# A change to a kernel

A Trainium2 kernel in raw Bass. Each change is traced through the code before it is run; then its result is given, and at the end why.

## The inputs

From the reference program:

~~~python
kernel_name = 'mk_decoder_postln_d1_seqx_r4_c6f8db'
~~~

The reference program's inputs, by name, type and shape:

~~~text
x: float32 [1, 2048, 256]
ctx_1024: float32 [1, 1601, 256]
L0_attn_Wq: float32 [256, 1024]
L0_attn_Wkv: float32 [256, 2048]
L0_attn_Wout: float32 [1024, 256]
L0_attn_b_out: float32 [256]
L0_attn_pos_emb: float32 [64, 64]
L0_xattn_Wq: float32 [256, 256]
L0_xattn_bq: float32 [256]
L0_xattn_Wk: float32 [256, 256]
L0_xattn_bk: float32 [256]
L0_xattn_Wv: float32 [256, 256]
L0_xattn_bv: float32 [256]
L0_xattn_Wo: float32 [256, 256]
L0_xattn_bo: float32 [256]
L0_ffn_U1: float32 [256, 64]
L0_ffn_V1: float32 [64, 1024]
L0_ffn_b1: float32 [1024]
L0_ffn_U2: float32 [1024, 64]
L0_ffn_V2: float32 [64, 256]
L0_ffn_b2: float32 [256]
~~~

## The kernel

This version passes the check below. Parts that the changes do not touch are left out, as marked.

~~~python
import concourse.bass as bass
from concourse import mybir
from contextlib import ExitStack
F32 = mybir.dt.float32
F32R = mybir.dt.float32r
I16 = mybir.dt.int16
I32 = mybir.dt.int32
ALU = mybir.AluOpType
ACT = mybir.ActivationFunctionType
AX = mybir.AxisListType
N, D = 2048, 256
H, C, T = 16, 64, 64
P = 128
# ... lines 14 to 69 left out
def load_early(eng, A, loaded):
    c, parts = A["ctx_1024"][0], early_parts(A)
    eng.dma_start(parts["cx"][:, 0:MT - 1, :],
                  c[0:(MT - 1) * P, :].rearrange("(t p) d -> p t d", p=P)).then_inc(loaded, 16)
    eng.dma_start(parts["cx"][0:MR, MT - 1, :], c[(MT - 1) * P:M, :]).then_inc(loaded, 16)
    eng.dma_start(parts["Wk2"], A["L0_xattn_Wk"].rearrange("(c p) n -> p c n", p=P)).then_inc(loaded, 16)
    eng.dma_start(A["Wq2"][:, :, :], A["L0_xattn_Wq"].rearrange("(c p) n -> p c n", p=P)).then_inc(loaded, 16)
    for k in range(DC):
        eng.dma_start(parts["bk"][:, k:k + 1],
                      A["L0_xattn_bk"][k * P:(k + 1) * P].rearrange("(p a) -> p a", a=1)).then_inc(loaded, 16)
        eng.dma_start(A["bq"][:, k:k + 1],
                      A["L0_xattn_bq"][k * P:(k + 1) * P].rearrange("(p a) -> p a", a=1)).then_inc(loaded, 16)
def attention(nc, A):
    x, Wq, Wkv, pos = A["x"], A["L0_attn_Wq"], A["L0_attn_Wkv"], A["L0_attn_pos_emb"]
    ident, attn, furthest_all, started, waited = A["ident"], A["attn"], A["furthest_all"], A["ident_ready"], A["waited"]
    with ExitStack() as ctx:
# ... lines 86 to 89 left out
        def sem(name):
            return ctx.enter_context(nc.semaphore(name))
# ... lines 92 to 112 left out
        cut = sb("cut", [P, 2, W])
# ... lines 114 to 601 left out
        def _(dve):
# ... lines 603 to 670 left out
            def half_max(g, u, half):
                dve.wait_ge(bank_full, g * 4 + (u * 2 + half + 1))
                cols = slice(HALF, TAIL + 1) if half else slice(0, HALF)
                nc.vector.tensor_reduce(mx[:, u, half:half + 1], Sc[:, cols], AX.X, ALU.max).then_inc(dve_unit, 1)
# ... lines 675 to 678 left out
            def bias(g, u):
                dve.wait_ge(dve_unit, g * 2 * UNIT + (u * UNIT + UNIT))
                nc.vector.tensor_reduce(nbias[:, u:u + 1], mx[:, u, 0:3], AX.X, ALU.max,
                                        negate=True).then_inc(bias_ready, 1)
            def add_halves(g):
                dve.wait_ge(exp_done, g * 4 + 4)
                nc.vector.tensor_reduce(rowsum[:, :], sums[:, :, :], AX.X, ALU.add).then_inc(summed, 1)
# ... lines 686 to 740 left out
def general_attention(nc, A):
    x, Wq, Wkv, pos = A["x"], A["L0_attn_Wq"], A["L0_attn_Wkv"], A["L0_attn_pos_emb"]
    ident, attn, furthest_all, waited = A["ident"], A["attn"], A["furthest_all"], A["waited"]
    with ExitStack() as ctx:
# ... lines 745 to 748 left out
        def sem(name):
            return ctx.enter_context(nc.semaphore("all_" + name))
# ... lines 751 to 758 left out
        qT = sb("qT", [C, N])
# ... lines 760 to 811 left out
        def _(sp):
            with sp.If(needed(sp) > 0):
# ... lines 814 to 821 left out
                with sp.Fori(0, H) as h:
                    wait_apart(sp, slot_full, h * HEAD + X_SLOTS, waited)
                    for dst, src, lo in ((wq, Wq, 0), (wk, Wkv, 0), (wv, Wkv, H * C)):
                        sp.dma_start(dst[:, :, :], src[:, bass.ds(h * C + lo, C)]
# ... lines 826 to 830 left out
        def _(act):
            with act.If(needed(act) > 0):
                def empty(n, par, dst, src, **kw):
                    act.wait_ge(slot_full, n + 1)
                    nc.scalar.activation(dst, src, ACT.Copy, **kw).then_inc(slot_out, 1)
# ... lines 836 to 840 left out
                with act.Fori(0, H) as h:
                    base = h * HEAD + X_SLOTS
                    for b in range(N // BANK):
                        empty(base + b, b % 2, qT[:, b * BANK:(b + 1) * BANK], ring[b % 2][0:C, :],
# ... lines 845 to 850 left out
                    with act.Fori(0, NT) as t:
                        u = h * NT + t
                        act.wait_ge(slot_out, h * HEAD + t * 4 + (X_SLOTS + PROJ))
                        nc.scalar.activation(q_now[:, :], qT[:, bass.ds(t * P, P)], ACT.Copy).then_inc(q_ready, 1)
# ... lines 855 to 925 left out
        def _(dve):
            nc.vector.tensor_reduce(satrow[:, :], furthest_all[:, :], AX.X, ALU.max).then_inc(sat_done, 1)
            dve.wait_ge(sat_turned, 1)
            nc.vector.tensor_reduce(satone[:, :], out[0:1, 0:P], AX.X, ALU.max).then_inc(sat_done, 1)
            dve.wait_ge(sat_done, 2)
            nc.vector.tensor_scalar(flag[:, :], satone[:, :], SATURATED, None, ALU.is_gt).then_inc(flag_ready, 1)
            with dve.If(needed(dve) > 0):
# ... lines 933 to 940 left out
                with dve.Fori(0, H) as h:
                    with dve.Fori(0, NT) as t:
# ... lines 943 to 966 left out
                            wait_apart(dve, pieced, at + 2, piece_waited)
                        nc.vector.tensor_tensor(enc[:, :], Sc[:, :], enc[:, :], ALU.add).then_inc(stepped, 1)
                        after(u, 6)
                        nc.vector.tensor_reduce(nbias[:, :], enc[:, :], AX.X, ALU.max, negate=True)\
                            .then_inc(bias_ready, 1)
                        wait_apart(dve, out_full, u + 1, waited)
                        nc.vector.reciprocal(rsum[:, :], out[:, C:VW]).then_inc(rsum_done, 1)
                        wait_apart(dve, rsum_done, u + 1, waited)
                        nc.vector.tensor_scalar(attn[:, t, bass.ds(h * C, C)], out[:, 0:C], rsum[:, 0:1],
                                                None, ALU.mult).then_inc(out_read, 1)
def cross_and_ffn(nc, A, out):
    with ExitStack() as ctx:
        def sb(name, shape, dt=F32):
            return ctx.enter_context(nc.sbuf_tensor(name, shape, dt))
        def pb(name, shape, dt=F32):
            return ctx.enter_context(nc.psum_tensor(name, shape, dt))
        def sem(name):
            return ctx.enter_context(nc.semaphore(name))
        ident, attn, started, waited = A["ident"], A["attn"], A["ident_ready"], A["waited"]
        KI = H * C // P
        R, FF = A["L0_ffn_U1"].shape[1], A["L0_ffn_V1"].shape[1]
        FC = FF // P
        EPS = 1e-5
        Wout = sb("Wout", [P, KI, D])
        Wq2, bq = A["Wq2"], A["bq"]
        WqT = sb("WqT", [P, DC, D])
        WqR = sb("WqR", [P, DC, D])
        WkT = sb("WkT", [P, DC, D])
        Wqk = sb("Wqk", [P, DC, D])
        bqk = sb("bqk", [P, DC])
        Wv2 = sb("Wv2", [P, DC, D])
        Wo2 = sb("Wo2", [P, DC, D])
        U1 = sb("U1", [P, DC, R])
        V1 = sb("V1", [P, FF // 2])
        b1 = sb("b1", [P, FC])
        U2 = sb("U2", [P, FC, R])
        V2 = sb("V2", [P, D])
        WvT = sb("WvT", [P, DC, D])
        Wvo = sb("Wvo", [P, DC, D])
        bvT = sb("bvT", [P, DC, P])
        bvo = sb("bvo", [P, D])
        b_out = sb("b_out", [P, D])
        bv = sb("bv", [P, D])
        bo = sb("bo", [P, D])
        b2 = sb("b2", [P, D])
        early = early_parts(A)
        cx, Wk2, bk = early["cx"], early["Wk2"], early["bk"]
        cxT = sb("cxT", [P, DC, M])
        K2T = sb("K2T", [P, DC, M])
        Vx = sb("Vx", [P, MT, D + 1])
        at = sb("at", [P, KI * P])
        atT = sb("atT", [P, KI, P])
        xin = sb("xin", [P, D])
        xb = sb("xb", [P, D])
        y1 = sb("y1", [P, D])
        y2 = sb("y2", [P, D])
        y3 = sb("y3", [P, D])
        x1 = sb("x1", [P, D])
        x1q = sb("x1q", [P, D])
        x1b = sb("x1b", [P, 2, D])
        x1T = sb("x1T", [P, DC, P])
        pr = sb("pr", [P, M])
        prT = sb("prT", [P, MT, P])
        x2 = sb("x2", [P, D])
        x2b = sb("x2b", [P, D])
        x2T = sb("x2T", [P, DC, P])
        pT = sb("pT", [P, P])
        hT = sb("hT", [P, FC, P])
        qT = sb("qT", [P, P])
        res = sb("res", [P, D])
        st6 = sb("st6", [P, 3, 6])
        mv = sb("mv", [P, 3, 2])
        ve = sb("ve", [P, 3])
        rstd = sb("rstd", [P, 3])
        half = sb("half", [P, 1])
        mx = sb("mx2", [P, 4])
        nbias = sb("nbias2", [P, 1])
        rs = sb("rs2", [P, 1])
        Sc = pb("Sc2", [P, 4 * BANK])
        ring = [pb(f"ring2{i}", [P, BANK]) for i in range(2)]
# ... lines 1047 to 1053 stand in the diff
        const2 = sem("const2")
        slot_full = sem("slot_full2")
        slot_out = sem("slot_out2")
        misc_full = sem("misc_full")
        misc_read = sem("misc_read")
        s_full = sem("s_full")
        maxed = sem("maxed")
        bias_ready = sem("bias_ready2")
        exp_done = sem("exp_done2")
        acc_full = sem("acc_full")
        rs_done = sem("rs_done")
        y2_done = sem("y2_done")
        xb_done = sem("xb_done")
        stat_done = sem("stat_done")
        var_done = sem("var_done")
        eps_done = sem("eps_done")
        rstd_done = sem("rstd_done")
        x1_done = sem("x1_done")
        x1q_done = sem("x1q_done")
        ones_in = sem("ones_in")
        keyed = sem("keyed")
        x2_done = sem("x2_done")
        res_done = sem("res_done")
        x1b_done = sem("x1b_done")
# ... lines 1078 to 1085 stand in the diff
            return {name: k for k, name in enumerate(n for n, s in order if s in stages)}
        def stages_of(t):
            if isinstance(t, int):
                return "X" if t < 0 else "XY" if t == 0 else "YZ" if t == NT - 1 else "XYZ"
            return "XYZ"
        VSLOTS = [(0, 1), (1, 1)] + [(2 * k, 2) for k in range(1, MT // 2)] + [(MT - 1, 1)]
        FUSED = 4 * len(MB) + 4
        FIRST_TILE = FUSED + 4
        CTX_SLOTS = FIRST_TILE + len(VSLOTS)
        def bank_of(base, k):
            return (base + k) % 2 if isinstance(base, int) else k % 2
        def at_iteration(order, t, before):
            n = {s: len([1 for _, q in order if q == s]) for s in "XYZ"}
            if isinstance(t, int) and t <= 0:
                return before + (n["X"] if t == 0 else 0)
            return before + 2 * n["X"] + n["Y"] + (n["X"] + n["Y"] + n["Z"]) * (t - 1)
        def end_of(order, before):
            n = {s: len([1 for _, q in order if q == s]) for s in "XYZ"}
            return at_iteration(order, NT - 1, before) + n["Y"] + n["Z"]
# ... lines 1105 to 1112 stand in the diff
                sp.dma_start(V1[rows, :], A["L0_ffn_V1"][:, i * FF // 2:(i + 1) * FF // 2]).then_inc(loaded, 16)
                sp.dma_start(V2[rows, :], A["L0_ffn_V2"]).then_inc(loaded, 16)
# ... lines 1115 to 1121 stand in the diff
            def load(t):
                sp.dma_start(at[:, :], attn[:, t, :]).then_inc(at_in, 16)
                sp.dma_start(xin[:, :], A["x"][0, bass.ds(t * P, P), :]).then_inc(xin_in, 16)
            def store(t):
                wait_apart(sp, res_done, t + 1, waited)
                sp.dma_start(out[0, bass.ds(t * P, P), :], res[:, :]).then_inc(stored, 16)
            load(0)
            def reload(t):
                a1 = numbered(ORDER, stages_of(t))["atT1"]
                first = isinstance(t, int) and t < 0
                base = FIRST_TILE if first else at_iteration(ORDER, t, CTX_SLOTS)
                wait_apart(sp, slot_full, base + a1 + 1, waited)
                wait_apart(sp, xb_done, t + 2, waited)
                load(t + 2)
            reload(-1)
            reload(0)
            with sp.Fori(1, NT - 2) as t:
                reload(t)
                store(t - 1)
            store(NT - 3)
            store(NT - 2)
            store(NT - 1)
            sp.wait_ge(stored, NT * 16)
        @block.gpsimd
        def _(pool):
            nc.gpsimd.memset(half[:, :], -0.5).then_inc(const2, 1)
            pool.wait_ge(const2, 1)
            nc.gpsimd.memset(Vx[:, :, D:D + 1], 1.0).then_inc(const2, 1)
            pool.wait_ge(const2, 2)
            pool.wait_ge(loaded, LOADS * 16)
            pool.wait_ge(slot_out, FUSED + 4)
            nc.gpsimd.tensor_tensor(bo[:, :], bo[:, :], bvo[:, :], ALU.add).then_inc(const2, 1)
            pool.wait_ge(const2, 3)
            def inverse_deviation(k, norm):
                wait_apart(pool, var_done, k + 1, waited)
                nc.gpsimd.tensor_scalar(ve[:, norm:norm + 1], mv[:, norm, 1:2], EPS, 1.0,
                                        ALU.add, ALU.mult).then_inc(eps_done, 1)
                pool.wait_ge(eps_done, k + 1)
                nc.gpsimd.tensor_tensor(rstd[:, norm:norm + 1], ve[:, norm:norm + 1], half[:, :],
                                        ALU.pow).then_inc(rstd_done, 1)
            def input_residual(t):
                pool.wait_ge(xin_in, t * 16 + 16)
                if not (isinstance(t, int) and t == 0):
                    pool.wait_ge(misc_read, at_iteration(MISC, t - 2, 0)
                                 + numbered(MISC, stages_of(t - 2))["Wout"] + 1)
                nc.gpsimd.tensor_tensor(xb[:, :], xin[:, :], b_out[:, :], ALU.add).then_inc(xb_done, 1)
            def body(t, X=True, Z=True):
                s = numbered(NORM, ("X" if X else "") + ("Z" if Z else ""))
                base = at_iteration(NORM, t, 0)
                if Z:
                    inverse_deviation(base + s["x2"], 1)
                    pool.wait_ge(x2_done, t)
                    nc.gpsimd.tensor_tensor(x2b[:, :], x2[:, :], b2[:, :], ALU.add).then_inc(x2b_done, 1)
                if X:
                    input_residual(t + 1)
                    inverse_deviation(base + s["x1"], 0)
                    pool.wait_ge(x1_done, t + 2)
                    nc.gpsimd.tensor_tensor(x1b[:, (t + 1) % 2, :], x1[:, :], bo[:, :], ALU.add)\
                        .then_inc(x1b_done, 1)
                if Z:
                    inverse_deviation(base + s["x3"], 2)
            body(-1, Z=False)
            body(0, Z=False)
            with pool.Fori(1, NT - 1) as t:
                body(t)
            body(NT - 1, X=False)
            base = end_of(NORM, 0)
            inverse_deviation(base, 1)
            pool.wait_ge(x2_done, NT)
            nc.gpsimd.tensor_tensor(x2b[:, :], x2[:, :], b2[:, :], ALU.add).then_inc(x2b_done, 1)
            inverse_deviation(base + 1, 2)
        @block.scalar
        def _(act):
            act.wait_ge(const2, 2)
            act.wait_ge(ctx_in, EARLY * 16)
            def empty(n, dst, src, func=ACT.Copy, par=None, **kw):
                act.wait_ge(slot_full, n + 1)
                nc.scalar.activation(dst, src(ring[par]), func, **kw).then_inc(slot_out, 1)
            def square(r):
                return r[:, :].rearrange("p (c n) -> p c n", n=D)
            empty(0, WqT[:, :, :], square, par=0)
            empty(1, WkT[:, :, :], square, par=1)
            n = 2
            for c in range(DC):
                for lo, w in MB:
                    empty(n, cxT[:, c, lo:lo + w], lambda r: r[:, 0:w], par=n % 2)
                    n += 1
                if c == 0:
                    empty(n, Wqk[:, :, :], square, par=n % 2)
                    empty(n + 1, bqk[:, :], lambda r: r[:, 0:DC], par=(n + 1) % 2)
                    n += 2
            for c in range(DC):
                for lo, w in MB:
                    empty(n, K2T[:, c, lo:lo + w], lambda r: r[:, 0:w], ACT.Identity, par=n % 2,
                          bias=bqk[:, c:c + 1])
                    n += 1
            empty(n, WvT[:, :, :], lambda r: r[:, :].rearrange("p (c n) -> p c n", n=D), par=n % 2)
            empty(n + 1, bvT[:, :, :], lambda r: r[:, 0:DC * P].rearrange("p (c n) -> p c n", n=P), par=(n + 1) % 2)
            empty(n + 2, Wvo[:, :, :], lambda r: r[:, :].rearrange("p (c n) -> p c n", n=D), par=n % 2)
            empty(n + 3, bvo[:, :], lambda r: r[:, 0:D], par=(n + 1) % 2)
            n += 4
            def body(t, stages, entry=True, rest=True):
                s = numbered(ORDER, stages)
                base = at_iteration(ORDER, t, CTX_SLOTS) if stages != "Z" else end_of(ORDER, CTX_SLOTS)
                if not rest:
                    base = FIRST_TILE
                def out_of(name, dst, src, func=ACT.Copy, **kw):
                    empty(base + s[name], dst, src, func, par=bank_of(base, s[name]), **kw)
                def chunks(r):
                    return r[:, 0:DC * P].rearrange("p (c q) -> p c q", q=P)
                def quad(r):
                    return r[:, :].rearrange("p (c q) -> p c q", q=P)
                if "X" in stages and entry:
                    for j in range(2):
                        out_of(f"atT{j}", atT[:, 4 * j:4 * j + 4, :], quad)
                if "Y" in stages:
                    act.wait_ge(bias_ready, t + 1)
                    nc.scalar.activation(pr[:, :], Sc[:, 0:M], ACT.Exp, bias=nbias[:, 0:1]).then_inc(exp_done, 1)
                if "Z" in stages:
                    out_of("x2T", x2T[:, :, :], chunks)
                if "Y" in stages:
                    for j in range(2):
                        out_of(f"prT{j}", prT[:, 4 * j:4 * j + 4, :], quad)
                if "Z" in stages:
                    out_of("pT", pT[:, :], lambda r: r[:, 0:P])
                if "Y" in stages:
                    out_of("prT2", prT[:, 8:12, :], quad)
                    out_of("prT3", prT[0:MR, 12, :], lambda r: r[0:MR, 0:P])
                if "Z" in stages:
                    for i in range(2):
                        k = s[f"h{i}"]
                        act.wait_ge(slot_full, base + k + 1)
                        for j in range(4):
                            f = 4 * i + j
                            last = nc.scalar.activation(hT[:, f, :], ring[bank_of(base, k)][:, j * P:(j + 1) * P],
                                                        ACT.Gelu_apprx_tanh, bias=b1[:, f:f + 1])
# ... lines 1258 to 1267 stand in the diff
            for lo, k in VSLOTS:
                rows = MR if lo + k == MT else P
                empty(n, Vx[0:rows, lo:lo + k, 0:D],
                      lambda r: r[0:rows, 0:k * D].rearrange("p (t d) -> p t d", d=D), par=n % 2)
                n += 1
            body(-1, "X", entry=False)
            body(0, "XY")
            with act.Fori(1, NT - 1) as t:
                body(t, "XYZ")
            body(NT - 1, "YZ")
            body(NT, "Z")
        @block.tensor
        def _(pe):
            pe.wait_ge(ctx_in, EARLY * 16)
            def done(last):
                last.then_inc(slot_full, 1)
            for n, W in enumerate((Wq2, Wk2)):
                for e in range(DC):
                    for c in range(DC):
                        last = nc.tensor.transpose(ring[n][:, e * D + c * P:e * D + (c + 1) * P],
                                                   W[:, c, e * P:(e + 1) * P], ident[:, :])
                done(last)
            n = 2
            for c in range(DC):
                for b, (lo, w) in enumerate(MB):
                    pe.wait_ge(slot_out, n - 1)
                    for j in range((w + P - 1) // P):
                        rows = min(P, w - j * P)
                        last = nc.tensor.transpose(ring[n % 2][:, j * P:j * P + rows],
                                                   cx[0:rows, 4 * b + j, c * P:(c + 1) * P], ident[0:rows, 0:rows])
                    done(last)
                    n += 1
                if c == 0:
                    pe.wait_ge(keyed, DC + 1)
                    pe.wait_ge(slot_out, n - 1)
                    for k in range(DC):
                        for e in range(DC):
                            last = nc.tensor.matmul(ring[n % 2][:, k * D:(k + 1) * D], WkT[:, e, k * P:(k + 1) * P],
                                                    WqR[:, e, :], start=e == 0, stop=e == DC - 1)
                    done(last)
                    pe.wait_ge(slot_out, n)
                    for k in range(DC):
                        for e in range(DC):
                            last = nc.tensor.matmul(ring[(n + 1) % 2][:, k:k + 1], WqR[:, e, k * P:(k + 1) * P],
                                                    bk[:, e:e + 1], start=e == 0, stop=e == DC - 1)
                    done(last)
                    n += 2
            pe.wait_ge(slot_out, n)
            for c in range(DC):
                for lo, w in MB:
                    pe.wait_ge(slot_out, n - 1)
                    for k in range(DC):
                        last = nc.tensor.matmul(ring[n % 2][:, 0:w], Wqk[:, k, c * P:(c + 1) * P],
# ... lines 1321 to 1327 stand in the diff
                    last = nc.tensor.transpose(ring[n % 2][:, e * D + c * P:e * D + (c + 1) * P],
                                               Wv2[:, c, e * P:(e + 1) * P], ident[:, :])
            done(last)
            pe.wait_ge(slot_out, n)
            for e in range(DC):
                last = nc.tensor.transpose(ring[(n + 1) % 2][:, e * P:(e + 1) * P], bv[:, e * P:(e + 1) * P],
                                           ident[:, :])
            done(last)
            pe.wait_ge(slot_out, n + 1)
            for c in range(DC):
                for e in range(DC):
                    last = nc.tensor.matmul(ring[n % 2][:, c * D:(c + 1) * D], WvT[:, e, c * P:(c + 1) * P],
                                            Wo2[:, e, :], start=e == 0, stop=e == DC - 1)
            done(last)
            pe.wait_ge(slot_out, n + 2)
            for e in range(DC):
                last = nc.tensor.matmul(ring[(n + 1) % 2][:, 0:D], bvT[:, e, :], Wo2[:, e, :],
                                        start=e == 0, stop=e == DC - 1)
            done(last)
            n += 4
            def body(t, stages, entry=True, rest=True):
                s = numbered(ORDER, stages)
                base = at_iteration(ORDER, t, CTX_SLOTS) if stages != "Z" else end_of(ORDER, CTX_SLOTS)
                if not rest:
                    base = FIRST_TILE
                m = numbered(MISC, stages)
                mbase = at_iteration(MISC, t, 0) if stages != "Z" else end_of(MISC, 0)
                def slot(name):
                    pe.wait_ge(slot_out, base + s[name] - 1)
                    return ring[bank_of(base, s[name])]
                def into_misc(name):
                    if isinstance(mbase, int) and mbase + m[name] == 0:
                        return
                    pe.wait_ge(misc_read, mbase + m[name])
                def filled(name):
                    pe.wait_ge(slot_out, base + s[name] + 1)
                def two_transposes(name, src):
                    r = slot(name)
                    for c in range(DC):
                        last = nc.tensor.transpose(r[:, c * P:(c + 1) * P], src[:, c * P:(c + 1) * P], ident[:, :])
                    done(last)
                def scores(b):
                    lo, w = MB[b]
                    for c in range(DC):
                        last = nc.tensor.matmul(Sc[:, lo:lo + w], x1T[:, c, :], K2T[:, c, lo:lo + w],
                                                start=c == 0, stop=c == DC - 1)
                    last.then_inc(s_full, 1)
                def four_transposes(name, src, first, count=4, last_rows=P):
                    r = slot(name)
                    for j in range(count):
                        lo = (first + j) * P
                        w = last_rows if j == count - 1 else P
                        last = nc.tensor.transpose(r[0:w, j * P:(j + 1) * P], src[:, lo:lo + w], ident[:, :])
                    done(last)
                X, Y, Z = (q in stages for q in "XYZ")
                if Y:
                    if not (isinstance(t, int) and t == 0):
                        pe.wait_ge(exp_done, t)
                    pe.wait_ge(slot_out, base)
                    scores(0)
                if Y:
                    scores(1)
                if X and entry:
                    pe.wait_ge(at_in, t * 16 + 32)
                    for j in range(2):
                        four_transposes(f"atT{j}", at, 4 * j)
                if Y:
                    scores(2)
                    scores(3)
                if X and entry:
                    filled("atT1")
                    into_misc("Wout")
                    for k in range(KI):
                        last = nc.tensor.matmul(misc[:, 0:D], atT[:, k, :], Wout[:, k, :],
                                                start=k == 0, stop=k == KI - 1)
                    last.then_inc(misc_full, 1)
                if Z:
                    pe.wait_ge(x2_done, t)
                    two_transposes("x2T", x2)
                if Y:
                    pe.wait_ge(exp_done, t + 1)
                    four_transposes("prT0", pr, 0)
                    four_transposes("prT1", pr, 4)
                if Z:
                    r = slot("pT")
                    filled("x2T")
                    for c in range(DC):
                        for i in range(2):
                            last = nc.tensor.matmul(r[i * R:(i + 1) * R, 0:P], U1[:, c, :], x2T[:, c, :],
                                                    start=c == 0, stop=c == DC - 1)
                    done(last)
                if Y:
                    four_transposes("prT2", pr, 8)
                    four_transposes("prT3", pr, 12, 1, MR)
                def weighted(tiles):
                    for k in tiles:
                        rows = MR if k == MT - 1 else P
                        last = nc.tensor.matmul(acc[:, 0:D + 1], prT[0:rows, k, :], Vx[0:rows, k, :],
                                                start=k == 0, stop=k == MT - 1)
                    return last
                if Y:
                    filled("prT1")
                    if not (isinstance(t, int) and t == 0):
                        pe.wait_ge(y2_done, t)
                    weighted(range(8))
                if Z:
                    filled("pT")
                    r = [slot(f"h{i}") for i in range(2)]
                    for j in range(4):
                        for i in range(2):
                            rows = slice(i * R, (i + 1) * R)
                            last = nc.tensor.matmul(r[i][:, j * P:(j + 1) * P], V1[rows, j * P:(j + 1) * P],
                                                    pT[rows, :], start=True, stop=True)
                    last.then_inc(slot_full, 2)
                if Y:
                    filled("prT3")
# ... lines 1444 to 1452 stand in the diff
                    for j in range(FC // 2):
                        for i in range(2):
                            f = i * FC // 2 + j
# ... lines 1456 to 1467 stand in the diff
                pe.wait_ge(slot_out, n - 1)
                for j in range(m):
                    rows = MR if lo + j == MT - 1 else P
                    at0 = (lo + j) * P
                    for k in range(DC):
                        last = nc.tensor.matmul(ring[n % 2][0:rows, j * D:(j + 1) * D], cxT[:, k, at0:at0 + rows],
                                                Wvo[:, k, :], start=k == 0, stop=k == DC - 1)
                done(last)
                n += 1
            assert n == CTX_SLOTS + 2
            body(-1, "X", entry=False)
            body(0, "XY")
            with pe.Fori(1, NT - 1) as t:
                body(t, "XYZ")
            body(NT - 1, "YZ")
            body(NT, "Z")
        @block.vector
        def _(dve):
            def summed_up(mk, y, residual):
                dve.wait_ge(misc_full, mk + 1)
                nc.vector.tensor_tensor(y[:, :], misc[:, 0:D], residual, ALU.add).then_inc(misc_read, 1)
                dve.wait_ge(misc_read, mk + 1)
            def moments(k, which, y):
                nc.vector.bn_stats(st6[:, which, :], y[:, :]).then_inc(stat_done, 1)
                wait_apart(dve, stat_done, k + 1, waited)
                nc.vector.bn_aggr(mv[:, which, :], st6[:, which, :]).then_inc(var_done, 1)
            def scaled(k, which, y, dst, signal, width=D):
                dve.wait_ge(rstd_done, k + 1)
                nc.vector.tensor_scalar(dst[:, 0:width], y[:, 0:width], mv[:, which, 0:1], rstd[:, which:which + 1],
                                        ALU.subtract, ALU.mult).then_inc(signal, 1)
            def body(t, stages):
                X, Y, Z = (q in stages for q in "XYZ")
                s = numbered(NORM, stages)
                last_z = stages == "Z"
                base = end_of(NORM, 0) if last_z else at_iteration(NORM, t, 0)
                m = numbered(MISC, stages)
                mbase = end_of(MISC, 0) if last_z else at_iteration(MISC, t, 0)
                if Z:
                    dve.wait_ge(y2_done, t)
                    moments(base + s["x2"], 1, y2)
                if Y:
                    dve.wait_ge(s_full, t * 4 + 1)
                    bank_max(0)
                if Z:
                    scaled(base + s["x2"], 1, y2, x2, x2_done)
                if Y:
                    for b in range(1, 4):
                        dve.wait_ge(s_full, t * 4 + (b + 1))
                        bank_max(b)
                    dve.wait_ge(maxed, t * 4 + 4)
                    nc.vector.tensor_reduce(nbias[:, 0:1], mx[:, :], AX.X, ALU.max, negate=True)\
                        .then_inc(bias_ready, 1)
                if X:
                    dve.wait_ge(xb_done, t + 2)
                    summed_up(mbase + m["Wout"], y1, xb[:, :])
                    moments(base + s["x1"], 0, y1)
                    if not (isinstance(t, int) and t < 0):
                        dve.wait_ge(x1b_done, t + 1)
                    scaled(base + s["x1"], 0, y1, x1q, x1q_done, D - 1)
                    scaled(base + s["x1"], 0, y1, x1, x1_done)
                if Y:
                    dve.wait_ge(acc_full, t + 1)
                    nc.vector.reciprocal(rs[:, :], acc[:, D:D + 1]).then_inc(rs_done, 1)
                    dve.wait_ge(rs_done, t + 1)
                    dve.wait_ge(x1b_done, t + 1)
                    nc.vector.scalar_tensor_tensor(y2[:, :], acc[:, 0:D], rs[:, 0:1], x1b[:, t % 2, :],
                                                   ALU.mult, ALU.add).then_inc(y2_done, 1)
                if Z:
                    dve.wait_ge(x2b_done, t)
                    summed_up(mbase + m["V2"], y3, x2b[:, :])
                    moments(base + s["x3"], 2, y3)
                    if not (isinstance(t, int) and t == 1):
                        dve.wait_ge(stored, (t - 1) * 16)
                    scaled(base + s["x3"], 2, y3, res, res_done)
            def bank_max(b):
                lo, w = MB[b]
                nc.vector.tensor_reduce(mx[:, b:b + 1], Sc[:, lo:lo + w], AX.X, ALU.max).then_inc(maxed, 1)
            nc.vector.memset(x1q[:, D - 1:D], 1.0).then_inc(ones_in, 1)
            dve.wait_ge(ctx_in, EARLY * 16)
            dve.wait_ge(slot_out, 1)
# ... lines 1548 to 1551 left out
            dve.wait_ge(loaded, LOADS * 16)
            body(-1, "X")
# ... lines 1554 to 1558 left out
            body(NT, "Z")
# ... lines 1560 to 1583 left out
_INS = ["x", "ctx_1024", "L0_attn_Wq", "L0_attn_Wkv", "L0_attn_Wout", "L0_attn_b_out", "L0_attn_pos_emb",
        "L0_xattn_Wq", "L0_xattn_bq", "L0_xattn_Wk", "L0_xattn_bk", "L0_xattn_Wv", "L0_xattn_bv", "L0_xattn_Wo",
        "L0_xattn_bo", "L0_ffn_U1", "L0_ffn_V1", "L0_ffn_b1", "L0_ffn_U2", "L0_ffn_V2", "L0_ffn_b2"]
# ... lines 1587 to 1601 left out
~~~

## The check

Each version is built for the chip and then run in the instruction-level simulator with its race detector on. The run must end, and the outputs must be finite and agree with the reference within bounds. A version can fail by a data race, a semaphore race, a deadlock, NaN or inf, wrong values, a read of memory that it has not written, or a refusal by the build. The simulator fills memory that was never written with NaN and refuses most reads of bytes that still belong to an earlier tile.

## Change 1, to the kernel above

~~~diff
--- before.py
+++ after.py
@@ -1047,7 +1047,8 @@
         acc = pb("acc", [P, BANK])
         misc = pb("misc", [P, BANK])
         loaded = sem("loaded")
-        LOADS = 21
+        LOADS = 18
+        values_in = sem("values_in")
         ctx_in = A["ctx_in"]
         at_in = sem("at_in")
         xin_in = sem("xin_in")
@@ -1078,8 +1079,8 @@
         x2b_done = sem("x2b_done")
         stored = sem("stored")
         ORDER = [("atT0", "X"), ("atT1", "X"), ("x2T", "Z"), ("prT0", "Y"), ("prT1", "Y"),
-                 ("pT", "Z"), ("prT2", "Y"), ("prT3", "Y"), ("h0", "Z"), ("h1", "Z"), ("x1T", "X"),
-                 ("qT", "Z")]
+                 ("pT", "Z"), ("prT2", "Y"), ("prT3", "Y"), ("h0", "Z"), ("h1", "Z"), ("qT", "Z"),
+                 ("x1T", "X")]
         MISC = [("Wout", "X"), ("V2", "Z")]
         NORM = [("x2", "Z"), ("x1", "X"), ("x3", "Z")]
         def numbered(order, stages):
@@ -1105,8 +1106,11 @@
         block = ctx.enter_context(nc.Block())
         @block.sync
         def _(sp):
-            for dst, name in ((Wv2, "L0_xattn_Wv"), (Wout, "L0_attn_Wout"),
-                              (Wo2, "L0_xattn_Wo"), (U1, "L0_ffn_U1"), (U2, "L0_ffn_U2")):
+            for dst, name in ((Wv2, "L0_xattn_Wv"), (Wo2, "L0_xattn_Wo")):
+                sp.dma_start(dst[:, :, :], A[name].rearrange("(c p) n -> p c n", p=P)).then_inc(values_in, 16)
+            sp.dma_start(bv[:, :], A["L0_xattn_bv"].rearrange("(a n) -> a n", a=1).broadcast_to([P, D]))\
+                .then_inc(values_in, 16)
+            for dst, name in ((Wout, "L0_attn_Wout"), (U1, "L0_ffn_U1"), (U2, "L0_ffn_U2")):
                 sp.dma_start(dst[:, :, :], A[name].rearrange("(c p) n -> p c n", p=P)).then_inc(loaded, 16)
             for i in range(2):
                 rows = slice(i * R, (i + 1) * R)
@@ -1115,7 +1119,7 @@
             for f in range(FC):
                 sp.dma_start(b1[:, f:f + 1],
                              A["L0_ffn_b1"][f * P:(f + 1) * P].rearrange("(p a) -> p a", a=1)).then_inc(loaded, 16)
-            for dst, name in ((b_out, "L0_attn_b_out"), (bv, "L0_xattn_bv"), (bo, "L0_xattn_bo"),
+            for dst, name in ((b_out, "L0_attn_b_out"), (bo, "L0_xattn_bo"),
                               (b2, "L0_ffn_b2")):
                 sp.dma_start(dst[:, :], A[name].rearrange("(a n) -> a n", a=1).broadcast_to([P, D]))\
                     .then_inc(loaded, 16)
@@ -1258,10 +1262,10 @@
                         last.then_inc(slot_out, 1)
                 if not rest:
                     return
+                if "Z" in stages:
+                    out_of("qT", qT[:, :], lambda r: r[:, 0:P])
                 if "X" in stages:
                     out_of("x1T", x1T[:, :, :], chunks)
-                if "Z" in stages:
-                    out_of("qT", qT[:, :], lambda r: r[:, 0:P])
             act.wait_ge(loaded, LOADS * 16)
             body(-1, "X", rest=False)
             n += 2
@@ -1321,7 +1325,7 @@
                                                 cxT[:, k, lo:lo + w], start=k == 0, stop=k == DC - 1)
                     done(last)
                     n += 1
-            pe.wait_ge(loaded, LOADS * 16)
+            pe.wait_ge(values_in, 3 * 16)
             pe.wait_ge(slot_out, n - 1)
             for e in range(DC):
                 for c in range(DC):
@@ -1444,9 +1448,6 @@
                     weighted(range(8, MT)).then_inc(acc_full, 1)
                 if not rest:
                     return
-                if X:
-                    pe.wait_ge(x1q_done, t + 2)
-                    two_transposes("x1T", x1q)
                 if Z:
                     r = slot("qT")
                     filled("h1")
@@ -1456,12 +1457,16 @@
                             last = nc.tensor.matmul(r[i * R:(i + 1) * R, 0:P], U2[:, f, :], hT[:, f, :],
                                                     start=j == 0, stop=j == FC // 2 - 1)
                     done(last)
+                if X:
+                    pe.wait_ge(x1q_done, t + 2)
+                    two_transposes("x1T", x1q)
                 if Z:
                     filled("qT")
                     into_misc("V2")
                     last = nc.tensor.matmul(misc[:, 0:D], qT[:, :], V2[:, :], start=True, stop=True)
                     last.then_inc(misc_full, 1)
             pe.wait_ge(ones_in, 1)
+            pe.wait_ge(loaded, LOADS * 16)
             body(-1, "X", rest=False)
             n += 2
             for lo, m in VSLOTS:
~~~

### Trace

1. Hunks in order.
   - `LOADS` goes from 21 to 18, and semaphore `values_in` is added.
   - `ORDER` puts `qT` before `x1T`. This touches the `ring` banks and the slot numbers on `slot_full`/`slot_out`.
   - SP: Wv2, Wo2 and bv load first and count on `values_in`. Wout, U1 and U2 stay on `loaded`, and bv leaves the later broadcast loop.
   - ACT: the `qT` evacuation comes before the `x1T` one.
   - PE: the wait before the Wv2 transposes becomes `pe.wait_ge(values_in, 3 * 16)`.
   - PE: the x1q transposes move behind the U2 matmuls.
   - PE: `pe.wait_ge(loaded, LOADS * 16)` is added before `body(-1, "X", rest=False)`.

2. Counting `loaded`. Before: 5 weights, 2×2 for V1/V2, FC for b1 and 4 broadcasts make 13 + FC = 21, so FC = 8. After: 3 + 4 + 8 + 3 = 18. The full count is 288, exactly what ACT, Pool, DVE and PE wait for. `values_in` gets Wv2, Wo2 and bv: 3 × 16 = 48, exactly what PE waits for. The Trainium skill's DMA page says that only a full count proves landing when several DMAs share a semaphore. Both waits are for the full total, so no partial sum can satisfy them.

3. Readers of the three moved tensors. `Wv2[:, c, ...]` and `bv[:, e * P:...]` are read by PE transposes, and `Wo2[:, e, :]` by the PE matmuls for Wvo and bvo. All stand behind the 48 wait on the same queue. ACT's evacuations to WvT, bvT, Wvo and bvo read only `ring`, behind `slot_full`. Pool's sum reads `bo` and `bvo`; bo is still on `loaded` and bvo is covered by `slot_out` >= FUSED + 4. The printed DVE code reads none of the three; four DVE lines are left out and carry no changed line.

4. Does PE touch anything on `loaded` before its later wait? Between the two waits it uses Wv2, bv, Wo2, WvT, bvT and ident. Wout is first read in `body(-1, "X", rest=False)`, directly after the new wait; Wvo is used in the VSLOTS loop. U1, V1, U2 and V2 come in the Z stages, later still. Every one lies behind 288. ACT reads b1 behind its own `act.wait_ge(loaded, LOADS * 16)`, and Pool reads b_out and b2 behind its own.

5. Slot numbers. X: atT0 0, atT1 1, x1T 2. XY: atT0, atT1, prT0..prT3 0 to 5, x1T 6. YZ: x2T 0, prT0 1, prT1 2, pT 3, prT2 4, prT3 5, h0 6, h1 7, qT 8. Each is as before, because x1T and qT are both present only in XYZ. XYZ: atT0 0, atT1 1, x2T 2, prT0 3, prT1 4, pT 5, prT2 6, prT3 7, h0 8, h1 9, qT 10, x1T 11. So only the loop changes. SP's `reload` uses atT1, number 1, unchanged.

6. Bases. `FUSED = 4 * len(MB) + 4` is 20 with four score groups, FIRST_TILE 24; with 13 context tiles (prT index 12 is the last) VSLOTS has 8 entries, giving CTX_SLOTS 32. For t=-1, x1T is slot 34, and atT0/atT1 were 24/25. For t=0 base is 35 and there are 7 slots. For t=1 base is 42, t=2 54, t=14 198, and t=15 (YZ) 210. Loop bases are even, so `k % 2` equals the true parity.

7. Trip t=1 on PE. h0 is slot 50 (bank 0), h1 51 (bank 1), and `slot_full` rises by 2 to 52. `slot("qT")` waits `slot_out` >= 51: h0 evacuated, bank 0 free. `filled("h1")` waits 52: all of hT written. The U2 matmuls fill bank 0 and `done` gives 53. `two_transposes("x1T", x1q)` waits `slot_out` >= 52: h1 evacuated, bank 1 free. `done` gives 54. `filled("qT")` waits 53, then V2 is applied.

8. ACT in the same trip: after both h groups it takes qT at `slot_full` >= 53 from bank 0, then x1T at >= 54 from bank 1. The order and banks match PE, and `slot_out` is increased by ACT alone, so each value has one meaning. The next trip's atT0, slot 54 in bank 0, waits `slot_out` >= 53, meaning qT is out. Trip 14: qT is 208 and x1T 209; then `body(15)` has base 210.

9. Is x1T ready when the scores need it, now that it is the last slot? `pe.wait_ge(slot_out, base)` before `scores(0)` is 54 for t=2 and 210 for t=15, which includes slot 53 or 209. That closes it.

10. Overwrites. x1T is rewritten by ACT only after a `slot_full` from PE transposes issued after that trip's scores; the Trainium skill's tensor engine page says matmuls complete in program order. qT is rewritten after the next U2 group, which follows the previous V2 matmul on PE. x1q is rewritten by DVE after `misc_full` of the next Wout matmul, which PE issues after this trip's x1T transposes. The later placement of the transposes keeps all three.

11. Can the moved `pe.wait_ge(x1q_done, t + 2)` close a cycle? DVE's x1q in trip t needs s_full, misc_full of Wout, xb_done, rstd_done and x1b_done t+1. PE issues the scores and Wout earlier in the body; Pool's input residual needs `misc_read` of trip t-1's Wout, and its x1 deviation needs only DVE's variance. None needs this trip's qT or V2. Conversely qT needs hT, pT, x2T and x2_done t, and DVE makes x2 before its X part. DVE's wait for V2 comes at its end. No cycle results.

12. Operands keep their shapes, memories and start partitions: the U2 product goes to partition halves of one bank as before, now bank 0. No tensor is added, and one semaphore more is small beside the 256 on the core, of which some are reserved.

13. Forecast: no fault emerges. The riskiest new access is the scores' read of x1T from the last slot of the previous trip, closed by `pe.wait_ge(slot_out, base)`. Next is PE's first read of Wout, closed by the relocated `loaded` wait. A pass is expected.

Verdict before the run: it passes the check (chance of passing: 95 in 100).

### Result

The version passed the check. It also gave the right result on a Trainium2 chip.

## Why change 1 passed

A near version deadlocked:

~~~text
DeadlockException: Deadlock detected!
simulate(): machine quiescent with 35 timeline(s) still parked — deadlock:
  core 0 I-15129: parked on SemWait { wait: SyncWait { sync_type: semaphore, id: 165, ant_name: Some("slot_full2"), wait_mode: sem_ge_imm, wait_value: Some(37), wait_reg: None }, receive_overhead_ns: 0 }
  core 0 I-15209: parked on SemWait { wait: SyncWait { sync_type: semaphore, id: 178, ant_name: Some("var_done"), wait_mode: sem_ge_imm, wait_value: Some(2), wait_reg: None }, receive_overhead_ns: 8 }
[cut]
~~~

From that version to this one:

~~~diff
--- before.py
+++ after.py
@@ -1048,5 +1048,6 @@
         misc = pb("misc", [P, BANK])
         loaded = sem("loaded")
-        LOADS = 21
+        LOADS = 18
+        values_in = sem("values_in")
         ctx_in = A["ctx_in"]
         at_in = sem("at_in")
@@ -1106,6 +1107,9 @@
         @block.sync
         def _(sp):
-            for dst, name in ((Wv2, "L0_xattn_Wv"), (Wout, "L0_attn_Wout"),
-                              (Wo2, "L0_xattn_Wo"), (U1, "L0_ffn_U1"), (U2, "L0_ffn_U2")):
+            for dst, name in ((Wv2, "L0_xattn_Wv"), (Wo2, "L0_xattn_Wo")):
+                sp.dma_start(dst[:, :, :], A[name].rearrange("(c p) n -> p c n", p=P)).then_inc(values_in, 16)
+            sp.dma_start(bv[:, :], A["L0_xattn_bv"].rearrange("(a n) -> a n", a=1).broadcast_to([P, D]))\
+                .then_inc(values_in, 16)
+            for dst, name in ((Wout, "L0_attn_Wout"), (U1, "L0_ffn_U1"), (U2, "L0_ffn_U2")):
                 sp.dma_start(dst[:, :, :], A[name].rearrange("(c p) n -> p c n", p=P)).then_inc(loaded, 16)
             for i in range(2):
@@ -1116,5 +1120,5 @@
                 sp.dma_start(b1[:, f:f + 1],
                              A["L0_ffn_b1"][f * P:(f + 1) * P].rearrange("(p a) -> p a", a=1)).then_inc(loaded, 16)
-            for dst, name in ((b_out, "L0_attn_b_out"), (bv, "L0_xattn_bv"), (bo, "L0_xattn_bo"),
+            for dst, name in ((b_out, "L0_attn_b_out"), (bo, "L0_xattn_bo"),
                               (b2, "L0_ffn_b2")):
                 sp.dma_start(dst[:, :], A[name].rearrange("(a n) -> a n", a=1).broadcast_to([P, D]))\
@@ -1322,5 +1326,5 @@
                     done(last)
                     n += 1
-            pe.wait_ge(loaded, LOADS * 16)
+            pe.wait_ge(values_in, 3 * 16)
             pe.wait_ge(slot_out, n - 1)
             for e in range(DC):
@@ -1454,4 +1458,7 @@
                                                     start=j == 0, stop=j == FC // 2 - 1)
                     done(last)
+                if X:
+                    pe.wait_ge(x1q_done, t + 2)
+                    two_transposes("x1T", x1q)
                 if Z:
                     filled("qT")
@@ -1460,4 +1467,5 @@
                     last.then_inc(misc_full, 1)
             pe.wait_ge(ones_in, 1)
+            pe.wait_ge(loaded, LOADS * 16)
             body(-1, "X", rest=False)
             n += 2
~~~

The change takes the x1q transposes from before the U2 matmuls and puts them after. Break point: the block must still be issued, once per X stage and in slot order. `two_transposes("x1T", x1q)` after `done(last)` of qT does this. In the loop, qT is number 10 and x1T is 11 on both PE and ACT.

The near version already has the new `ORDER` but no x1T transposes at all. PE then fills slots 0 to 33, so `slot_full2` stops at 34. ACT, in `body(-1, "X", entry=False)`, needs 35 for x1T (slot 34). PE in `body(0, "XY")` needs `slot_out` >= 35 before `scores(0)`.

The two printed waits are downstream of that:
- `slot_full2` >= 37 is SP's `reload(0)`: base 35, atT1 number 1, plus 1.
- `var_done` >= 2 is Pool's x1 deviation at t=0. DVE is held at `s_full` before its X part.

The ACT and PE waits are likely among the cut lines.

Deciding rule, from the code: every numbered slot that ACT empties must be filled by PE. The load split is safe because each wait asks for the full total, 48 and 288. The DMA page of the Trainium skill says only a full count proves landing.

The trace in hindsight. The forecast was right. Steps 5 to 9 decided it, matching PE and ACT slot by slot; steps 2 to 4 closed the load split.

Step 3, "four DVE lines are left out", is false: a further stretch of five follows `body(-1, "X")`, so at least nine are left out. That step's claim about DVE rests partly on them.

Step 12, "now bank 0", is false for `body(NT, "Z")`: base 219, qT number 4, slot 223, bank 1. The product was in bank 1 there before too.

Step 11's argument that no cycle forms is borne out by both passing runs.

To carry over. When a numbered slot is moved in an order shared by two engines, check that the producer still issues it once in every stage combination and in the consumer's order. When loads are split over two semaphores, recount both totals and find each tensor's first reader.
